# A change to a kernel

A Trainium2 kernel in raw Bass. Each change is traced through the code before it is run; then its result is given, and at the end why.

## The inputs

From the reference program:

~~~python
kernel_name = 'mk_gnn_resnorm_d4_gnn_r8_3b2ffe'
~~~

The reference program's inputs, by name, type and shape:

~~~text
x: float32 [6250, 256]
src: int32 [100000]
dst: int32 [100000]
edge_type_16: int32 [100000]
edge_type_8: int32 [100000]
L0_gnn_w1: float32 [256, 256]
L0_gnn_b1: float32 [256]
L0_gnn_g1: float32 [256]
L0_gnn_beta1: float32 [256]
L0_gnn_wr: float32 [256, 256]
L0_gnn_br: float32 [256]
L0_gnn_wroot: float32 [256, 256]
L0_gnn_w2: float32 [256, 256]
L0_gnn_b2: float32 [256]
L0_gnn_g2: float32 [256]
L0_gnn_beta2: float32 [256]
L1_gnn_W_rel: float32 [3, 8, 256, 256]
L1_gnn_W_root: float32 [3, 256, 256]
L1_gnn_bias: float32 [3, 256]
L2_gnn_relvectors: float32 [16, 256]
L2_gnn_w_ih: float32 [768, 256]
L2_gnn_w_hh: float32 [768, 256]
L2_gnn_b_ih: float32 [768]
L2_gnn_b_hh: float32 [768]
L3_gnn_W: float32 [256, 256]
L3_gnn_att_src: float32 [4, 64]
L3_gnn_att_dst: float32 [4, 64]
L3_gnn_bias: float32 [256]
L3_gnn_ln_gamma: float32 [256]
L3_gnn_ln_beta: float32 [256]
~~~

## The kernel

This version passes the check below. Parts that the changes do not touch are left out, as marked.

~~~python
from contextlib import ExitStack
import concourse.bass as bass
from concourse import mybir
F32 = mybir.dt.float32
BF16 = mybir.dt.bfloat16
I32 = mybir.dt.int32
ALU = mybir.AluOpType
ACT = mybir.ActivationFunctionType
AX = mybir.AxisListType.X
P = 128
N, D, E = 6250, 256, 100000
NT = -(-N // P)
NP = NT * P
LAST = N - (NT - 1) * P
EC = -(-E // P)
ELAST = E - (P - 1) * EC
TU = 7
TI = NT // TU
U = 16
HALF = U // 2
MAXCH = (P * EC + (NT + 1) * (P - 1)) // P
CI = -(-MAXCH // U)
NCH = CI * U
NB = NT + 1
SU = 16
SI = EC // SU
SREST = EC - SI * SU
# ... lines 28 to 31 left out
KD = D // P
# ... lines 33 to 38 left out
NPH = 8
assert NT == TU * TI and NCH == U * CI
class Link:
    def __init__(self, eng, sem):
        self.eng, self.sem, self.base, self.n = eng, sem, 0, 0
# ... lines 44 to 47 left out
    def enter(self, i, per_trip):
        self.outer, self.per_trip = self.base + self.n, per_trip
        self.base, self.n = self.outer + per_trip * i, 0
    def leave(self, trips):
        assert self.n == self.per_trip, self.n
        self.base, self.n = self.outer + self.per_trip * trips, 0
def program(nc, a, out):
    ctx = ExitStack()
    with ctx:
        def sb(name, shape, dt=F32):
            return ctx.enter_context(nc.sbuf_tensor(name, shape, dt))
        def sem(name):
            return ctx.enter_context(nc.semaphore(name))
        def dram(name, shape, dt=F32):
            return nc.dram_tensor(name, shape, dt, kind="Internal").ap()
        slots_d = dram("slots_d", [P * NCH, 4], I32)
# ... lines 64 to 67 left out
        X = sb("X", [P, NT, D])
        A = sb("A", [P, NT, W3])
        Y = sb("Y", [P, NT * D])
        Y3 = Y[:, :].rearrange("p (t d) -> p t d", d=D)
        edges = sb("edges", [P, 4, NCH], I32)
# ... lines 73 to 76 left out
        bucket_of = sb("bucket_of", [1, NCH], I32)
# ... lines 78 to 86 left out
        idx = sb("idx", [P, U], I32)
# ... lines 88 to 93 left out
        payload = gflat[:, 0:4 * EC].rearrange("p (e w) -> p e w", w=4).bitcast(I32)
        payload_f = gflat[:, 0:4 * EC].rearrange("p (e w) -> p e w", w=4)
        loaded = gflat[:, 0:4 * NCH].rearrange("p (c w) -> p c w", w=4).bitcast(I32)
        slot_row = gflat[:, 4 * EC:5 * EC].bitcast(I32)
        at0 = 5 * EC
        sc_idx = gflat[:, at0:at0 + SU].bitcast(I32)
        sc_pay = gflat[:, at0 + SU:at0 + 5 * SU].rearrange("p (u w) -> p u w", w=4).bitcast(I32)
# ... lines 101 to 104 left out
        chunk_no = aflat[:, 11 * EC:11 * EC + NCH]
        bucket_f = aflat[:, 12 * EC + 64:12 * EC + 64 + NCH]
# ... lines 107 to 112 left out
        wroot1 = Y[:, o1:o1 + L1 * KD * D].rearrange("p (l k d) -> p l k d", l=L1, k=KD)
# ... lines 114 to 143 left out
        w3 = Y[:, 0:KD * D].rearrange("p (k d) -> p k d", k=KD)
        o3 = KD * D
        att_s, att_t, bias3, gamma3, beta3 = (Y[:, o3 + k * D:o3 + (k + 1) * D] for k in range(5))
# ... lines 147 to 172 left out
        stats = sflat[:, 0:NT * 6].rearrange("p (t s) -> p t s", s=6)
        mv = sflat[:, NT * 6:NT * 8].rearrange("p (t s) -> p t s", s=2)
        mean_b, scale_b = stage[:, 0, :], stage[:, 1, :]
        out0 = oh[:, :, :].rearrange("p (s q) n -> p s (q n)", s=2)
        s_dve = sem("s_dve")
        s_pool = sem("s_pool")
        s_const = sem("s_const")
# ... lines 180 to 186 stand in the diff
        s_turn_w = sem("s_turn_w")
        s_wt = sem("s_wt")
        s_cnt = sem("s_cnt")
        s_tot = sem("s_tot")
        s_slot = sem("s_slot")
        s_blank = sem("s_blank")
        s_blank_d = sem("s_blank_d")
        s_sc = [sem(f"s_sc{k}") for k in range(2)]
# ... lines 195 to 198 left out
        s_turn = [sem(f"s_turn{k}") for k in range(NPH)]
        s_turned = [sem(f"s_turned{k}") for k in range(NPH)]
        s_prod = [sem(f"s_prod{k}") for k in range(NPH)]
        s_evac = [sem(f"s_evac{k}") for k in range(NPH)]
# ... lines 203 to 206 left out
        s_sq_used = sem("s_sq_used")
        s_h = sem("s_h")
        s_out0 = [sem(f"s_out0{k}") for k in range(2)]
        s_table = sem("s_table")
        s_var = sem("s_var")
        s_root = sem("s_root")
        s_acc0 = sem("s_acc0")
        s_x = sem("s_x")
        s_idx = [sem(f"s_idx{k}") for k in range(2)]
        s_g = [sem(f"s_g{k}") for k in range(U)]
        s_issue = sem("s_issue")
# ... lines 218 to 224 stand in the diff
        s_rel_act = sem("s_rel_act")
        s_rel_out = [sem(f"s_rel_out{k}") for k in range(2)]
        s_w2 = sem("s_w2")
        s_turn_w2 = sem("s_turn_w2")
        s_gru_w = sem("s_gru_w")
        s_rz = sem("s_rz")
# ... lines 231 to 234 left out
        s_w3 = sem("s_w3")
        s_att_row = sem("s_att_row")
        s_att_out = [sem(f"s_att_out{k}") for k in range(2)]
        s_logit = sem("s_logit")
        s_diag = sem("s_diag")
# ... lines 240 to 242 left out
        s_maxed = sem("s_maxed")
# ... lines 244 to 251 left out
        s_wr = sem("s_wr")
# ... lines 253 to 261 left out
        def all_rows(v):
            return v.rearrange("(o d) -> o d", o=1).broadcast_to([P, v.shape[0]])
        def over_tiles(v):
            return v.rearrange("p (o d) -> p o d", o=1).broadcast_to([P, NT, D])
        def tile_at(v, t, width=D):
            return v[:, bass.ds(t, 1), 0:width].rearrange("p o d -> p (o d)")
        def node_rows(table):
            return table.rearrange("(t p) d -> p t d", p=P)
        def before(j):
            return j if j == 0 else j - 1
        out_uses = [TI * ((TU + 1) // 2), TI * (TU // 2)]
        @block.sync
        def _(sp):
            sp.wait_ge(s_edge_pad, 4)
            for k, v in enumerate(edge_in):
                sp.dma_start(tmp(k, I32)[0:P - 1, :], v[0:(P - 1) * EC].rearrange("(p e) -> p e", e=EC))\
                    .then_inc(s_edge_in, 16)
                sp.dma_start(tmp(k, I32)[P - 1:P, 0:ELAST], v[(P - 1) * EC:E].rearrange("(o e) -> o e", o=1))\
                    .then_inc(s_edge_in, 16)
            for k, n in enumerate(mat0):
                sp.dma_start(nat0[:, k], a[n].rearrange("(b p) d -> p b d", p=P)).then_inc(s_w0, 16)
# ... lines 283 to 310 stand in the diff
                                 .rearrange("r p d -> p r d")).then_inc(s_wrel[layer], 16)
            load_wrel(0)
            load_wrel(1)
            for layer in range(L1):
# ... lines 315 to 328 stand in the diff
                sp.dma_start(nat2[:, k], a[n].rearrange("(b p) d -> p b d", p=P)).then_inc(s_w2, 16)
# ... lines 330 to 340 stand in the diff
                for j in range(TU):
                    sp.wait_ge(s_att_row, TU * i + j + 1)
                    sp.dma_start(att_d[bass.ds((TU * i + j) * P, P), :], att_row[:, j % 2, :])\
# ... lines 344 to 351 stand in the diff
            sp.wait_ge(s_out, 32)
        @block.gpsimd
        def _(pool):
            link = Link(pool, s_pool)
            pool.memset(tmp(0, I32), NT * P).then_inc(s_edge_pad, 1)
            for k in range(1, 4):
# ... lines 358 to 364 left out
            pool.iota(chunk_no, pattern=[[1, NCH]], base=0, channel_multiplier=0,
                      allow_small_or_imprecise_dtypes=True).then_inc(s_const, 1)
            pool.memset(ones[:, :], 1.0).then_inc(s_const, 1)
            pool.memset(X[:, NT - 1, :], 0.0).then_inc(s_x_pad, 1)
            link(pool.memset(blank, 0))
            pool.memset(blank.bitcast(F32)[:, :, 2:3], float(P)).then_inc(s_blank, 1)
            pool.wait_ge(s_slot, 1)
            pool.wait_ge(s_blank_d, 16)
            def scatter(k, s):
                pool.indirect_dma_start(
# ... lines 375 to 391 stand in the diff
            link(pool.tensor_copy(sc_pay[:, 0:SREST, :], payload[:, SU * SI:EC, :]))
            for k in range(SREST):
                scatter(k, s_scat)
            pool.wait_ge(s_scat, 16 * SREST)
            pool.dma_start(loaded, slots_d.rearrange("(p c) w -> p c w", p=P)).then_inc(s_edges, 16)
            def gathers(order, table, width, free, ahead):
                with pool.Fori(0, CI) as i:
                    for j in range(U):
                        if j % HALF == 0:
                            pool.wait_ge(s_idx[j // HALF], 16 * (CI * order + i + 1))
                        pool.wait_ge(free, ahead + U * i + j + 1)
                        pool.sem_inc(s_issue, 1)
                        pool.indirect_dma_start(
# ... lines 405 to 422 stand in the diff
        def _(act):
            def copy(o, v):
# ... lines 425 to 445 stand in the diff
            roots = [0]
            def root(v):
                roots[0] += 1
                act.wait_ge(s_var, roots[0])
                act.activation(v, v, ACT.Sqrt).then_inc(s_root, 1)
# ... lines 451 to 459 stand in the diff
            root(scale_b)
            act.wait_ge(s_h, 1)
            turn_tiles(1, lambda b, t: copy(stage[:, b, :], tile_at(Y3, t)))
            act.wait_ge(s_edges, 16)
            for w in range(4):
                act.copy(edges[:, w, :], loaded[:, :, w]).then_inc(s_planes, 1)
            act.wait_ge(s_add, U + NCH)
# ... lines 467 to 471 left out
            act.wait_ge(s_x, 1)
            for layer in range(L1):
                if layer:
                    act.wait_ge(s_add, U + NCH * (1 + layer))
                def rel_rows(i, j):
                    for q in (1, 3):
# ... lines 478 to 484 stand in the diff
                    turn_tiles(3, lambda b, t: copy(stage[:, b, :], tile_at(X, t)), rel_rows)
                else:
                    turn_tiles(3 + layer, lambda b, t: act.activation(stage[:, b, :], tile_at(A, t), ACT.Relu),
                               rel_rows)
            root(mv[:, :, 1])
            for k in range(2):
                for h in range(KD):
                    act.wait_ge(s_turn_w2, KD * k + h + 1)
                    copy(wt2[:, k, h, 0:512], ps[:, 2 * h, :])
                    copy(wt2[:, k, h, 512:G3], ps[:, 2 * h + 1, 0:G3 - 512]).then_inc(s_gru_w, 1)
            act.wait_ge(s_turn_w2, 2 * KD + 1)
            copy(relvec_t, ps[:, 4, 0:KD * R2].rearrange("p (k r) -> p k r", k=KD)).then_inc(s_gru_w, 1)
            act.wait_ge(s_turn_w2, 2 * KD + 2)
            copy(rel_gates[:, 0:512], ps[0:R2, 5, :])
# ... lines 499 to 505 stand in the diff
            with act.Fori(0, TI) as i:
                put2(i, 0)
# ... lines 508 to 515 stand in the diff
                    act.wait_ge(s_rz, TU * i + j + 1)
                    act.activation(gates, gates, ACT.Sigmoid).then_inc(s_gates, 1)
                    act.wait_ge(s_cand, TU * i + j + 1)
                    act.activation(nn, inn, ACT.Tanh).then_inc(s_tanh, 1)
            root(mv[:, :, 1])
            act.wait_ge(s_x, 3)
            turn_tiles(7, lambda b, t: copy(stage[:, b, :], tile_at(X, t)))
            with act.Fori(0, CI) as i:
                for j in range(U):
                    act.wait_ge(s_g[j], 16 * (CI * 5 + i + 1))
# ... lines 526 to 528 left out
                    ins.then_inc(s_diag, 1)
            act.wait_ge(s_shift, 1)
            act.activation(ex_l, t_l, ACT.Exp).then_inc(s_self, 1)
            with act.Fori(0, CI) as i:
# ... lines 533 to 541 left out
                        act.activation(wrow[:, j % 4, D:W3], lg[:, j % 4, 2, :], ACT.Exp).then_inc(s_ex, 1)
            root(mv[:, :, 1])
            root(mv[:, :, 1])
        @block.tensor
        def _(pe):
            pe.sem_inc(s_mm, U)
# ... lines 548 to 553 stand in the diff
                for b in range(KD):
                    for k in range(KD):
                        at = (b * KD + k) * P
                        ins = pe.transpose(ps[:, w, at:at + P], nat0[:, w, b, k * P:(k + 1) * P], ident[:, :])
                ins.then_inc(s_turn_w, 1)
# ... lines 559 to 565 stand in the diff
                    ins.then_inc(s_turn[ph], 1)
                with pe.Fori(0, TI) as i:
                    turn(i, 0)
# ... lines 569 to 575 stand in the diff
                    ins = pe.matmul(o, turned[:, b, k * P:(k + 1) * P], w[:, k, :], start=(k == 0), stop=(k == KD - 1))
# ... lines 577 to 583 stand in the diff
                pe.wait_ge(s_y, k + 1)
                pe.matmul(ps[:, 4, 0:D], ones[:, :], Y3[:, 0, :], start=True, stop=False, skip_group_check=True)
                with pe.Fori(0, (NT - 1) // 8) as i:
                    for j in range(8):
                        ins = pe.matmul(ps[:, 4, 0:D], ones[:, :], tile_at(Y3, 8 * i + j + 1), start=False,
                                        stop=(j == 7), skip_group_check=True)
                pe.drain().then_inc(s_sum, 1)
                pe.wait_ge(s_sq, NT * k + 1)
                pe.matmul(ps[:, 5, 0:D], ones[:, :], turned[:, 0, :], start=True, stop=False,
                          skip_group_check=True).then_inc(s_sq_used, 1)
                for j in range(1, TU):
                    pe.wait_ge(s_sq, NT * k + j + 1)
                    pe.matmul(ps[:, 5, 0:D], ones[:, :], turned[:, j % 2, :], start=False, stop=(j == TU - 1),
                              skip_group_check=True).then_inc(s_sq_used, 1)
                with pe.Fori(1, TI) as i:
                    for j in range(TU):
                        pe.wait_ge(s_sq, NT * k + TU * i + j + 1)
                        pe.matmul(ps[:, 5, 0:D], ones[:, :], turned[:, j % 2, :], start=False, stop=(j == TU - 1),
                                  skip_group_check=True).then_inc(s_sq_used, 1)
                pe.drain().then_inc(s_sum, 1)
            def sums(order, width):
                with pe.Fori(0, CI) as i:
                    for j in range(U):
                        c = NCH * order + U * i + j
                        pe.wait_ge(s_oh, c + 1)
                        pe.wait_ge(s_g[j], 16 * (CI * order + i + 1))
                        pe.wait_ge(s_add, U + c - BANKS + 1)
                        pe.matmul(ps[:, j % BANKS, 0:width], oh[:, j % OHS, :], g[:, j, 0:width],
                                  start=True, stop=True).then_inc(s_mm, 1)
            pe.wait_ge(s_cnt, 1)
            pe.matmul(ps[:, 5, 0:NB], upper, cnt_b, start=True, stop=True)
            pe.matmul(ps[:, 5, 64:64 + NB], ones[:, :], cnt_b, start=True, stop=True).then_inc(s_tot, 1)
            pe.wait_ge(s_wt, 4)
# ... lines 617 to 651 stand in the diff
            for w in range(2):
                for k in range(KD):
                    if w:
                        pe.wait_ge(s_gru_w, k + 1)
                    for b in range(nb2):
                        ins = pe.transpose(ps[:, 2 * k + b // 4, b % 4 * P:(b % 4 + 1) * P],
# ... lines 658 to 663 left out
            for o, lo, hi in ((ps[0:R2, 5, :], 0, 512), (ps[0:R2, 6, 0:G3 - 512], 512, G3)):
                for k in range(KD):
                    ins = pe.matmul(o, relvec_t[:, k, :], wt2[:, 0, k, lo:hi], start=(k == 0), stop=(k == KD - 1))
            ins.then_inc(s_turn_w2, 1)
            pe.wait_ge(s_gru_w, 2 * KD + 2)
            sums(4, D + R2)
# ... lines 670 to 676 stand in the diff
                                     ident[:, :])
                pe.transpose(ps[0:R2, 4 + j % 2, 0:P], cstage[:, j % 2, :], ident[:, :]).then_inc(s_turn[6], 1)
            with pe.Fori(0, TI) as i:
                turn2(i, 0)
                for j in range(TU):
# ... lines 682 to 689 stand in the diff
                        pe.matmul(rz, x_k, wt2[:, 0, k, 0:512], start=(k == 0), stop=False)
                        pe.matmul(rz, h_k, wt2[:, 1, k, 0:512], start=False, stop=False)
                    pe.matmul(rz, cturned[:, b, :], rel_gates[:, 0:512], start=False, stop=True)
                    for k in range(KD):
                        pe.matmul(inp, turned[:, b, k * P:(k + 1) * P], wt2[:, 0, k, 512:G3], start=(k == 0), stop=False)
                    pe.matmul(inp, cturned[:, b, :], rel_gates[:, 512:G3], start=False, stop=True)
                    for k in range(KD):
# ... lines 697 to 709 stand in the diff
                    pe.wait_ge(s_diag, U + c + 1)
                    pe.wait_ge(s_miss, c + 1)
                    pe.wait_ge(s_red, U + c - BANKS + 1)
                    o = ps[:, j % BANKS, :]
                    pe.matmul(o, ones[:, :], diag[:, j % 2].rearrange("p h e -> p (h e)"), start=True, stop=False)
                    pe.matmul(o, miss[:, j % OHS, :], big_ident[:, :, :].rearrange("p h e -> p (h e)"),
# ... lines 716 to 718 left out
            with pe.Fori(0, CI) as i:
                for k in range(U + 4):
# ... lines 721 to 724 left out
                    if 1 <= k <= U:
                        j = k - 1
                        t = pe.value_load(bucket_of[0:1, bass.ds(U * i + j, 1)], min_val=0, max_val=NT - 1)
# ... lines 728 to 731 left out
                    if k >= 4:
                        j = k - 4
                        pe.wait_ge(s_wr, U + U * i + j + 1)
                        pe.wait_ge(s_add3, U + U * i + j - BANKS + 1)
                        pe.matmul(ps[:, j % BANKS, 0:W3], ohb[:, j % OHB, :], wrow[:, j % 4, :], start=True, stop=True)\
                            .then_inc(s_mm3, 1)
        @block.vector
        def _(dve):
            link = Link(dve, s_dve)
            dve.sem_inc(s_add, U)
            dve.sem_inc(s_red, U)
# ... lines 743 to 748 stand in the diff
            link(dve.tensor_scalar(ident[:, :], col[:, :], prow, None, ALU.is_equal))
            for h in range(H):
                ins = dve.tensor_scalar(big_ident[:, h, :], ident[:, :], BIG, None, ALU.mult)
            ins.then_inc(s_ident, 1)
            dst_i, src_i, rel_i, typ_i, int_w = (tmp(k, I32) for k in range(5))
            bucket, node, work, rank, pos = (tmp(k) for k in range(5, 10))
# ... lines 755 to 761 left out
            link(dve.tensor_copy(payload[:, :, 0], src_i))
# ... lines 763 to 765 left out
            link(dve.scalar_tensor_tensor(payload[:, :, 1], node, float(NP), work, ALU.mult, ALU.add))
            link(dve.memset(pos, 0.0))
            with dve.Fori(0, NB) as b:
                link.enter(b, 5)
                link(dve.tensor_scalar(work, bucket, iota_b[:, bass.ds(b, 1)], None, ALU.is_equal))
                link(dve.tensor_tensor_scan(rank, work, work, 0.0, ALU.add, ALU.max))
                link(dve.tensor_scalar(cnt_b[:, bass.ds(b, 1)], rank[:, EC - 1:EC], 1.0, None, ALU.mult))
                link(dve.tensor_tensor(rank, rank, work, ALU.mult))
                link(dve.tensor_tensor(pos, pos, rank, ALU.add))
                link.leave(NB)
            dve.sem_inc(s_cnt, 1)
# ... lines 777 to 786 left out
            with dve.Fori(0, NB) as b:
                link.enter(b, 2)
                link(dve.tensor_scalar(work, bucket, iota_b[:, bass.ds(b, 1)], base_b[:, bass.ds(b, 1)],
                                       ALU.is_equal, ALU.mult))
                link(dve.tensor_tensor(pos, pos, work, ALU.add))
                link.leave(NB)
# ... lines 793 to 797 left out
            dve.scalar_tensor_tensor(slot_row, node, float(NCH), work, ALU.mult, ALU.add).then_inc(s_slot, 1)
            bf, cn = bucket_f[0:1, :], chunk_no[0:1, :]
            link(dve.memset(bf, 0.0))
            with dve.Fori(0, NT - 1) as b:
                link.enter(b, 1)
                link(dve.scalar_tensor_tensor(bf, cn, end_b[0:1, bass.ds(b, 1)], bf, ALU.is_ge, ALU.add))
                link.leave(NT - 1)
            link(dve.tensor_copy(bucket_of[0:1, :], bf))
# ... lines 806 to 814 stand in the diff
                dve.sem_inc(s_var, 1)
                dve.wait_ge(s_root, roots[0])
                link(dve.reciprocal(v, v))
            def batch_norm(k, gamma, beta):
                link(dve.tensor_scalar(Y3[:, NT - 1, :], Y3[:, NT - 1, :], pmask, None, ALU.mult))
                dve.sem_inc(s_y, 1)
                dve.wait_ge(s_sum, 2 * k + 1)
                link(dve.tensor_scalar(mean_b, ps[:, 4, 0:D], 1.0 / N, None, ALU.mult))
                link(dve.tensor_tensor(Y3, Y3, over_tiles(mean_b), ALU.subtract))
                link(dve.tensor_scalar(Y3[:, NT - 1, :], Y3[:, NT - 1, :], pmask, None, ALU.mult))
                dve.sem_inc(s_dev, 1)
                dve.wait_ge(s_sum, 2 * k + 2)
                link(dve.tensor_scalar(scale_b, ps[:, 5, 0:D], 1.0 / N, EPS, ALU.mult, ALU.add))
# ... lines 828 to 831 left out
            def layer_norm(v):
                with dve.Fori(0, TI) as i:
                    link.enter(i, 1)
# ... lines 835 to 837 left out
                    link.leave(TI)
# ... lines 839 to 848 left out
                with dve.Fori(0, TI) as i:
                    link.enter(i, 1)
                    for j in range(TU):
                        t = TU * i + j
                        ins = dve.tensor_scalar(tile_at(v, t), tile_at(v, t), mv[:, bass.ds(t, 1), 0],
                                                mv[:, bass.ds(t, 1), 1], ALU.subtract, ALU.mult)
                    link(ins)
                    link.leave(TI)
            def sums(order, with_types=False):
                def one_hot(i, j):
                    c = NCH * order + U * i + j
                    dve.wait_ge(s_mm, U + c - OHS + 1)
                    if with_types:
                        dve.tensor_scalar(g[:, j, D:D + R2], col[:, 0:R2], edges_f[:, 3, bass.ds(U * i + j, 1)],
                                          None, ALU.is_equal)
                    dve.tensor_scalar(oh[:, j % OHS, :], col[:, :], edges_f[:, 2, bass.ds(U * i + j, 1)],
                                      None, ALU.is_equal).then_inc(s_oh, 1)
                with dve.Fori(0, CI) as i:
                    one_hot(i, 0)
                    one_hot(i, 1)
                    for j in range(U):
                        if j + 2 < U:
                            one_hot(i, j + 2)
                        c = NCH * order + U * i + j
                        t = dve.value_load(bucket_of[0:1, bass.ds(U * i + j, 1)], min_val=0, max_val=NT - 1)
                        dve.wait_ge(s_mm, U + c + 1)
# ... lines 875 to 878 left out
                        dve.tensor_tensor(tile_at(A, t), tile_at(A, t), ps[:, j % BANKS, 0:D], ALU.add)\
                            .then_inc(s_add, 1)
                dve.wait_ge(s_add, U + NCH * (order + 1))
            dve.wait_ge(s_rows0, 16 * 7)
            evacuate(0, lambda i, j: dve.tensor_tensor(tile_at(Y3, TU * i + j), ps[:, j % 2, 0:D], B1, ALU.add))
            batch_norm(0, G1, BETA1)
# ... lines 885 to 895 stand in the diff
            batch_norm(1, G2, BETA2)
# ... lines 897 to 903 stand in the diff
                    for q in (0, 2):
# ... lines 905 to 919 stand in the diff
            link(dve.memset(A2, 0.0))
            link(dve.memset(counts, 0.0))
            dve.sem_inc(s_x, 1)
            sums(4, True)
            dve.wait_ge(s_w2, 80)
            link(dve.tensor_tensor(b_ih[:, 0:512], b_ih[:, 0:512], b_hh[:, 0:512], ALU.add))
            with dve.Fori(0, TI) as i:
# ... lines 927 to 937 stand in the diff
                    dve.wait_ge(s_tanh, t + 1)
                    link(dve.tensor_tensor(hn, tile_at(X, t), nn, ALU.subtract))
                    link(dve.tensor_tensor(hn, hn, gates[:, D:2 * D], ALU.mult))
                    link(dve.tensor_tensor(hn, hn, nn, ALU.add))
                    dve.tensor_tensor(tile_at(X, t), tile_at(X, t), hn, ALU.add).then_inc(s_gru, 1)
                    dve.wait_ge(s_gru, t + 1)
# ... lines 944 to 956 stand in the diff
                        link(dve.tensor_tensor(att_tmp, ps[:, b, 0:D], v, ALU.mult))
                        link(dve.tensor_reduce(tile_at(o, t, H), att_tmp.rearrange("p (h f) -> p h f", h=H),
                                               AX, ALU.add))
                    link(dve.tensor_scalar(att_row[:, b, D:W3], tile_at(src_l, t, H), 1.0, None, ALU.mult))
                    dve.sem_inc(s_att_row, 1)
                    dve.sem_inc(s_evac[7], 1)
                link.leave(TI)
            dve.sem_inc(s_logit, 1)
            link(dve.tensor_copy(max_l, src_l))
            def misses(i, j):
                dve.wait_ge(s_spread, U + U * i + j - OHS + 1)
                dve.tensor_scalar(miss[:, j % OHS, :], col[:, :], edges_f[:, 2, bass.ds(U * i + j, 1)], -1.0,
                                  ALU.is_equal, ALU.add).then_inc(s_miss, 1)
            with dve.Fori(0, CI) as i:
                misses(i, 0)
                misses(i, 1)
                for j in range(U):
                    if j + 2 < U:
                        misses(i, j + 2)
# ... lines 976 to 987 stand in the diff
            link(dve.tensor_tensor(t_l, src_l, dst_l, ALU.add))
            link(dve.scalar_tensor_tensor(t_l, t_l, 0.2, t_l, ALU.mult, ALU.max))
            link(dve.tensor_tensor(t_l, t_l, m_l, ALU.subtract))
            dve.sem_inc(s_shift, 1)
            dve.wait_ge(s_self, 1)
            link(dve.tensor_copy(A[:, :, D:W3], ex_l))
# ... lines 994 to 997 left out
            dve.sem_inc(s_acc0, 1)
            with dve.Fori(0, CI) as i:
                link.enter(i, 2 * U)
                for k in range(U + 5):
                    if k < U:
                        c = U * i + k
                        dve.wait_ge(s_mm3, U + c - OHB + 1)
                        dve.tensor_scalar(ohb[:, k % OHB, :], col[:, :], edges_f[:, 2, bass.ds(c, 1)], None,
                                          ALU.is_equal).then_inc(s_ohb, 1)
                    if 2 <= k < U + 2:
                        j, c = k - 2, U * i + k - 2
                        dve.wait_ge(s_dm, U + c + 1)
                        dve.wait_ge(s_g[j], 16 * (CI * 6 + i + 1))
# ... lines 1011 to 1015 left out
                    if 3 <= k < U + 3:
# ... lines 1017 to 1019 left out
                        dve.tensor_tensor(wrow[:, j % 4, 0:D].rearrange("p (h f) -> p h f", h=H),
                                          g[:, j, 0:D].rearrange("p (h f) -> p h f", h=H), ex, ALU.mult)\
                            .then_inc(s_wr, 1)
                    if k >= 5:
                        j, c = k - 5, U * i + k - 5
                        t = dve.value_load(bucket_of[0:1, bass.ds(c, 1)], min_val=0, max_val=NT - 1)
# ... lines 1026 to 1029 left out
                link.leave(CI)
            dve.wait_ge(s_add3, U + NCH)
# ... lines 1032 to 1035 left out
            link(dve.tensor_tensor(A2, A2, X[:, :, :], ALU.add))
# ... lines 1037 to 1039 left out
            link(dve.scalar_tensor_tensor(X[:, :, :], A2, 0.0, X[:, :, :], ALU.max, ALU.add))
            layer_norm(X)
            dve.sem_inc(s_x, 1)
_INS = ["x", "src", "dst", "edge_type_16", "edge_type_8"] + [f"L0_gnn_{n}" for n in (
    "w1", "b1", "g1", "beta1", "wr", "br", "wroot", "w2", "b2", "g2", "beta2")] + [
    "L1_gnn_W_rel", "L1_gnn_W_root", "L1_gnn_bias"] + [f"L2_gnn_{n}" for n in (
        "relvectors", "w_ih", "w_hh", "b_ih", "b_hh")] + [f"L3_gnn_{n}" for n in (
            "W", "att_src", "att_dst", "bias", "ln_gamma", "ln_beta")]
def kernel(**inputs):
# ... lines 1049 to 1057 left out
    out = nc.dram_tensor("out", (N, D), F32, kind="ExternalOutput").ap()
# ... lines 1059 to 1061 left out
~~~

## The check

Each version is built for the chip and then run in the instruction-level simulator with its race detector on. The run must end, and the outputs must be finite and agree with the reference within bounds. A version can fail by a data race, a semaphore race, a deadlock, NaN or inf, wrong values, a read of memory that it has not written, or a refusal by the build. The simulator fills memory that was never written with NaN and refuses most reads of bytes that still belong to an earlier tile.

## Change 1, to the kernel above

~~~diff
--- before.py
+++ after.py
@@ -180,7 +180,6 @@
         s_ident = sem("s_ident")
         s_edge_in = sem("s_edge_in")
         s_edge_pad = sem("s_edge_pad")
-        s_x_in = sem("s_x_in")
         s_x_pad = sem("s_x_pad")
         s_w0 = sem("s_w0")
         s_rows0 = sem("s_rows0")
@@ -218,7 +217,6 @@
         s_oh = sem("s_oh")
         s_mm = sem("s_mm")
         s_add = sem("s_add")
-        s_w1 = sem("s_w1")
         s_wrel = [sem(f"s_wrel{k}") for k in range(L1)]
         s_rel_mm = sem("s_rel_mm")
         s_rel_dve = sem("s_rel_dve")
@@ -283,28 +281,27 @@
             for k, n in enumerate(vec0):
                 sp.dma_start(rows0[:, k, :], all_rows(a[n])).then_inc(s_rows0, 16)
             sp.wait_ge(s_x_pad, 1)
-            sp.dma_start(X[:, 0:NT - 1, :], node_rows(a["x"][0:(NT - 1) * P, :])).then_inc(s_x_in, 16)
-            sp.dma_start(X[0:LAST, NT - 1, :], a["x"][(NT - 1) * P:N, :]).then_inc(s_x_in, 16)
+            sp.dma_start(X[:, 0:NT - 1, :], node_rows(a["x"][0:(NT - 1) * P, :])).then_inc(s_out0[0], 16)
+            sp.dma_start(X[0:LAST, NT - 1, :], a["x"][(NT - 1) * P:N, :]).then_inc(s_out0[1], 16)
             sp.wait_ge(s_blank, 1)
             sp.dma_start(slots_d.rearrange("(p c) w -> p c w", p=P), blank).then_inc(s_blank_d, 16)
             with sp.Fori(0, TI) as i:
                 for j in range(TU):
-                    sp.wait_ge(s_evac[1], TU * i + j + 1)
+                    sp.wait_ge(s_evac[1], 1 + TU * i + j + 1)
                     sp.dma_start(rows_d[bass.ds((TU * i + j) * P, P), :], out0[:, j % 2, :])\
                         .then_inc(s_out0[j % 2], 16)
-            def sweep_indices(order, word):
+            def sweep_indices(order, word, used, ahead):
                 with sp.Fori(0, CI) as i:
                     for h in range(2):
-                        for k in range(HALF * h, HALF * (h + 1)):
-                            sp.wait_ge(s_g[k], 16 * (CI * order + i))
+                        sp.wait_ge(used, ahead + U * i + HALF * (h + 1))
                         sp.dma_start(idx[:, HALF * h:HALF * (h + 1)],
                                      edges[:, word, bass.ds(U * i + HALF * h, HALF)]).then_inc(s_idx[h], 16)
             sp.wait_ge(s_planes, 4)
-            sweep_indices(0, 0)
+            sweep_indices(0, 0, s_mm, 0)
             sp.wait_ge(s_x, 1)
-            sp.dma_start(wroot1, a["L1_gnn_W_root"].rearrange("l (k p) d -> p l k d", p=P)).then_inc(s_w1, 16)
+            sp.dma_start(wroot1, a["L1_gnn_W_root"].rearrange("l (k p) d -> p l k d", p=P)).then_inc(s_rel_out[0], 16)
             sp.dma_start(bias1, a["L1_gnn_bias"].rearrange("(o l) d -> o l d", o=1).broadcast_to([P, L1, D]))\
-                .then_inc(s_w1, 16)
+                .then_inc(s_rel_out[1], 16)
             def load_wrel(layer):
                 for k in range(KD):
                     sp.dma_start(wrel[layer % 2][:, k], a["L1_gnn_W_rel"][layer, :, k * P:(k + 1) * P, :]
@@ -315,14 +312,14 @@
                 with sp.Fori(0, TI) as i:
                     for j in range(TU):
                         done = 2 * (NT * layer + TU * i + j + 1)
-                        sp.wait_ge(s_rel_dve, done)
-                        sp.wait_ge(s_rel_act, done)
+                        sp.wait_ge(s_rel_dve, 1 + done)
+                        sp.wait_ge(s_rel_act, 1 + done)
                         sp.dma_start(rel_d.rearrange("(r n) d -> n r d", r=R1)[bass.ds((TU * i + j) * P, P), :, :],
                                      rel_out[:, j % 2]).then_inc(s_rel_out[j % 2], 16)
                 if layer + 2 < L1:
-                    sp.wait_ge(s_prod[3 + layer], NT)
+                    sp.wait_ge(s_prod[3 + layer], 1 + NT)
                     load_wrel(layer + 2)
-                sweep_indices(1 + layer, 1)
+                sweep_indices(1 + layer, 1, s_mm, NCH * (1 + layer))
             sp.wait_ge(s_x, 2)
             sp.dma_start(node_rows(rows_d), X[:, :, :]).then_inc(s_table, 16)
             for k, n in enumerate(["L2_gnn_w_ih", "L2_gnn_w_hh"]):
@@ -330,11 +327,11 @@
             sp.dma_start(b_ih, all_rows(a["L2_gnn_b_ih"])).then_inc(s_w2, 16)
             sp.dma_start(b_hh, all_rows(a["L2_gnn_b_hh"])).then_inc(s_w2, 16)
             sp.dma_start(relvec, a["L2_gnn_relvectors"]).then_inc(s_w2, 16)
-            sweep_indices(4, 0)
+            sweep_indices(4, 0, s_mm, NCH * 4)
             sp.wait_ge(s_x, 3)
-            sp.dma_start(w3, a["L3_gnn_W"].rearrange("(k p) d -> p k d", p=P)).then_inc(s_w3, 16)
-            for v, n in ((att_s, "L3_gnn_att_src"), (att_t, "L3_gnn_att_dst")):
-                sp.dma_start(v, all_rows(a[n].rearrange("h f -> (h f)"))).then_inc(s_w3, 16)
+            sp.dma_start(w3, a["L3_gnn_W"].rearrange("(k p) d -> p k d", p=P)).then_inc(s_att_out[0], 16)
+            sp.dma_start(att_s, all_rows(a["L3_gnn_att_src"].rearrange("h f -> (h f)"))).then_inc(s_att_out[1], 16)
+            sp.dma_start(att_t, all_rows(a["L3_gnn_att_dst"].rearrange("h f -> (h f)"))).then_inc(s_w3, 16)
             for v, n in ((bias3, "L3_gnn_bias"), (gamma3, "L3_gnn_ln_gamma"), (beta3, "L3_gnn_ln_beta")):
                 sp.dma_start(v, all_rows(a[n])).then_inc(s_w3, 16)
             with sp.Fori(0, TI) as i:
@@ -344,8 +341,9 @@
                         .then_inc(s_att_out[j % 2], 16)
             sp.wait_ge(s_logit, 1)
             sp.dma_start(node_rows(src_logit_d), src_l).then_inc(s_table, 16)
-            sweep_indices(5, 0)
-            sweep_indices(6, 0)
+            sweep_indices(5, 0, s_diag, 0)
+            sp.wait_ge(s_diag, U + NCH)
+            sweep_indices(6, 0, s_wr, 0)
             sp.wait_ge(s_x, 4)
             sp.dma_start(node_rows(out[0:(NT - 1) * P, :]), X[:, 0:NT - 1, :]).then_inc(s_out, 16)
             sp.dma_start(out[(NT - 1) * P:N, :], X[0:LAST, NT - 1, :]).then_inc(s_out, 16)
@@ -375,17 +373,20 @@
                     out=slots_d, out_offset=bass.IndirectOffsetOnAxis(ap=sc_idx[:, k:k + 1], axis=0),
                     in_=sc_pay[:, k, :], in_offset=None).then_inc(s, 16)
             half = SU // 2
-            with pool.Fori(0, SI) as i:
-                link.enter(i, 4)
+            def stage_edges(at, h):
+                link(pool.tensor_copy(sc_idx[:, half * h:half * (h + 1)], slot_row[:, bass.ds(at, half)]))
+                link(pool.tensor_copy(sc_pay[:, half * h:half * (h + 1), :], payload[:, bass.ds(at, half), :]))
+                pool.sem_inc(s_issue, 1)
+                for k in range(half * h, half * (h + 1)):
+                    scatter(k, s_sc[h])
+            stage_edges(0, 0)
+            stage_edges(half, 1)
+            with pool.Fori(1, SI) as i:
+                link.enter(i - 1, 4)
                 for h in range(2):
                     pool.wait_ge(s_sc[h], 16 * half * i)
-                    at = SU * i + half * h
-                    link(pool.tensor_copy(sc_idx[:, half * h:half * (h + 1)], slot_row[:, bass.ds(at, half)]))
-                    link(pool.tensor_copy(sc_pay[:, half * h:half * (h + 1), :], payload[:, bass.ds(at, half), :]))
-                    pool.sem_inc(s_issue, 1)
-                    for k in range(half):
-                        scatter(half * h + k, s_sc[h])
-                link.leave(SI)
+                    stage_edges(SU * i + half * h, h)
+                link.leave(SI - 1)
             for h in range(2):
                 pool.wait_ge(s_sc[h], 16 * half * SI)
             link(pool.tensor_copy(sc_idx[:, 0:SREST], slot_row[:, SU * SI:EC]))
@@ -405,18 +406,18 @@
                             out=g[:, j, 0:width], out_offset=None, in_=table,
                             in_offset=bass.IndirectOffsetOnAxis(ap=idx[:, j:j + 1], axis=0)).then_inc(s_g[j], 16)
             for b in range(2):
-                pool.wait_ge(s_out0[b], 16 * out_uses[b])
+                pool.wait_ge(s_out0[b], 16 * (1 + out_uses[b]))
             gathers(0, rows_d, D, s_mm, 0)
             for layer in range(L1):
                 for b in range(2):
-                    pool.wait_ge(s_rel_out[b], 16 * (layer + 1) * out_uses[b])
+                    pool.wait_ge(s_rel_out[b], 16 * (1 + (layer + 1) * out_uses[b]))
                 gathers(1 + layer, rel_d, D, s_mm, NCH * (1 + layer))
             pool.wait_ge(s_table, 16)
             gathers(4, rows_d, D, s_mm, NCH * 4)
             pool.wait_ge(s_table, 32)
             gathers(5, src_logit_d, H, s_diag, 0)
             for b in range(2):
-                pool.wait_ge(s_att_out[b], 16 * out_uses[b])
+                pool.wait_ge(s_att_out[b], 16 * (1 + out_uses[b]))
             pool.wait_ge(s_diag, U + NCH)
             gathers(6, att_d, W3, s_wr, 0)
         @block.scalar
@@ -425,21 +426,23 @@
                 return act.activation(o, v, ACT.Copy)
             act.sem_inc(s_diag, U)
             act.sem_inc(s_ohts, U)
+            for s in s_turned + [s_rel_act]:
+                act.sem_inc(s, 1)
             for k in range(4):
                 act.wait_ge(s_turn_w, k + 1)
                 copy(wt[:, k].rearrange("p k (b o) -> p k b o", b=KD),
                      ps[:, k, :].rearrange("p (b k o) -> p k b o", b=KD, k=KD)).then_inc(s_wt, 1)
             def turn_tiles(ph, staged, extra=None, begin=0):
                 def put(i, j):
-                    act.wait_ge(s_turn[ph], TU * i + before(j))
+                    act.wait_ge(s_turn[ph], 1 + TU * i + before(j))
                     staged(j % 2, TU * i + j).then_inc(s_stage[ph], 1)
                 with act.Fori(0, TI) as i:
                     put(i, 0)
                     for j in range(TU):
                         if j + 1 < TU:
                             put(i, j + 1)
-                        act.wait_ge(s_turn[ph], TU * i + j + 1)
-                        act.wait_ge(s_prod[ph], TU * i + before(j))
+                        act.wait_ge(s_turn[ph], 1 + TU * i + j + 1)
+                        act.wait_ge(s_prod[ph], 1 + TU * i + before(j))
                         copy(turned[:, j % 2, :], ps[:, 6 + j % 2, 0:D]).then_inc(s_turned[ph], 1)
                         if extra:
                             extra(i, j)
@@ -451,9 +454,10 @@
             def squares(k):
                 with act.Fori(0, TI) as i:
                     for j in range(TU):
-                        act.wait_ge(s_sq_used, NT * k + TU * i + before(j))
+                        act.wait_ge(s_sq_used, 1 + NT * k + TU * i + before(j))
                         act.activation(turned[:, j % 2, :], tile_at(Y3, TU * i + j), ACT.Square).then_inc(s_sq, 1)
-            act.wait_ge(s_x_in, 32)
+            for b in range(2):
+                act.wait_ge(s_out0[b], 16)
             turn_tiles(0, lambda b, t: copy(stage[:, b, :], tile_at(X, t)))
             act.wait_ge(s_dev, 1)
             squares(0)
@@ -478,7 +482,7 @@
                         act.wait_ge(s_rel_mm, 4 * (NT * layer + TU * i + j) + q + 1)
                         if q == 1:
                             act.wait_ge(s_rel_out[j % 2], 16 * (
-                                out_uses[j % 2] * layer + ((TU + 1) // 2 if j % 2 == 0 else TU // 2) * i + j // 2))
+                                1 + out_uses[j % 2] * layer + ((TU + 1) // 2 if j % 2 == 0 else TU // 2) * i + j // 2))
                         copy(rel_out[:, j % 2, 2 * q:2 * q + 2, :].rearrange("p r d -> p (r d)"), ps[:, q, :])\
                             .then_inc(s_rel_act, 1)
                 if layer == 0:
@@ -499,7 +503,7 @@
             copy(rel_gates[:, 512:G3], ps[0:R2, 6, 0:G3 - 512]).then_inc(s_gru_w, 1)
             act.wait_ge(s_add, U + NCH * 5)
             def put2(i, j):
-                act.wait_ge(s_turn[6], TU * i + before(j))
+                act.wait_ge(s_turn[6], 1 + TU * i + before(j))
                 copy(stage[:, j % 2, :], tile_at(A, TU * i + j))
                 copy(cstage[:, j % 2, :], tile_at(counts, TU * i + j, R2))
                 copy(stage2[:, j % 2, :], tile_at(X, TU * i + j)).then_inc(s_stage[6], 1)
@@ -508,8 +512,8 @@
                 for j in range(TU):
                     if j + 1 < TU:
                         put2(i, j + 1)
-                    act.wait_ge(s_turn[6], TU * i + j + 1)
-                    act.wait_ge(s_prod[6], TU * i + before(j))
+                    act.wait_ge(s_turn[6], 1 + TU * i + j + 1)
+                    act.wait_ge(s_prod[6], 1 + TU * i + before(j))
                     copy(turned[:, j % 2, :], ps[:, 6 + j % 2, 0:D])
                     copy(turned2[:, j % 2, :], ps[:, 6 + j % 2, D:2 * D])
                     copy(cturned[:, j % 2, :], ps[0:R2, 4 + j % 2, 0:P]).then_inc(s_turned[6], 1)
@@ -548,6 +552,8 @@
             pe.sem_inc(s_spread, U)
             pe.sem_inc(s_dm, U)
             pe.sem_inc(s_mm3, U)
+            for s in s_turn + s_prod + [s_sq_used]:
+                pe.sem_inc(s, 1)
             pe.wait_ge(s_ident, 1)
             pe.wait_ge(s_w0, 64)
             for w in range(4):
@@ -559,7 +565,7 @@
             def turn_tiles(ph, products):
                 def turn(i, j):
                     pe.wait_ge(s_stage[ph], TU * i + j + 1)
-                    pe.wait_ge(s_turned[ph], TU * i + before(j))
+                    pe.wait_ge(s_turned[ph], 1 + TU * i + before(j))
                     for k in range(KD):
                         ins = pe.transpose(ps[:, 6 + j % 2, k * P:(k + 1) * P], stage[:, j % 2, k * P:(k + 1) * P],
                                            ident[:, :])
@@ -569,7 +575,7 @@
                     for j in range(TU):
                         if j + 1 < TU:
                             turn(i, j + 1)
-                        pe.wait_ge(s_turned[ph], TU * i + j + 1)
+                        pe.wait_ge(s_turned[ph], 1 + TU * i + j + 1)
                         products(i, j)
             def product(o, b, w):
                 for k in range(KD):
@@ -577,7 +583,7 @@
                 return ins
             def one_product(ph, w):
                 def products(i, j):
-                    pe.wait_ge(s_evac[ph], TU * i + before(j))
+                    pe.wait_ge(s_evac[ph], 1 + TU * i + before(j))
                     product(ps[:, j % 2, 0:D], j % 2, wt[:, w]).then_inc(s_prod[ph], 1)
                 turn_tiles(ph, products)
             def sum_nodes(k):
@@ -617,35 +623,35 @@
             one_product(0, 0)
             sum_nodes(0)
             def two_products(i, j):
-                pe.wait_ge(s_evac[1], TU * i + before(j))
+                pe.wait_ge(s_evac[1], 1 + TU * i + before(j))
                 product(ps[:, j % 2, 0:D], j % 2, wt[:, 1])
                 product(ps[:, 2 + j % 2, 0:D], j % 2, wt[:, 2]).then_inc(s_prod[1], 1)
             turn_tiles(1, two_products)
-            pe.wait_ge(s_evac[1], NT)
+            pe.wait_ge(s_evac[1], 1 + NT)
             sums(0, D)
             pe.wait_ge(s_add, U + NCH)
             one_product(2, 3)
             sum_nodes(1)
-            pe.wait_ge(s_w1, 32)
+            pe.wait_ge(s_rel_out[0], 16)
             for layer in range(L1):
                 w = wrel[layer % 2].rearrange("p k r d -> p k (r d)")
                 def rel_products(i, j):
                     t = NT * layer + TU * i + j
                     for q in range(4):
                         if q % 2:
-                            pe.wait_ge(s_rel_act, 2 * t)
+                            pe.wait_ge(s_rel_act, 1 + 2 * t)
                         else:
-                            pe.wait_ge(s_rel_dve, 2 * t)
+                            pe.wait_ge(s_rel_dve, 1 + 2 * t)
                         for k in range(KD):
                             ins = pe.matmul(ps[:, q, :], turned[:, j % 2, k * P:(k + 1) * P],
                                             w[:, k, q * 512:(q + 1) * 512], start=(k == 0), stop=(k == KD - 1))
                         ins.then_inc(s_rel_mm, 1)
-                    pe.wait_ge(s_evac[3 + layer], TU * i + j)
+                    pe.wait_ge(s_evac[3 + layer], 1 + TU * i + j)
                     product(ps[:, 4, 0:D], j % 2, wroot1[:, layer]).then_inc(s_prod[3 + layer], 1)
                 pe.wait_ge(s_wrel[layer], 32)
                 turn_tiles(3 + layer, rel_products)
-                pe.wait_ge(s_rel_act, 2 * NT * (layer + 1))
-                pe.wait_ge(s_rel_dve, 2 * NT * (layer + 1))
+                pe.wait_ge(s_rel_act, 1 + 2 * NT * (layer + 1))
+                pe.wait_ge(s_rel_dve, 1 + 2 * NT * (layer + 1))
                 sums(1 + layer, D)
                 pe.wait_ge(s_add, U + NCH * (2 + layer))
             pe.wait_ge(s_w2, 80)
@@ -670,7 +676,7 @@
             pe.wait_ge(s_add, U + NCH * 5)
             def turn2(i, j):
                 pe.wait_ge(s_stage[6], TU * i + j + 1)
-                pe.wait_ge(s_turned[6], TU * i + before(j))
+                pe.wait_ge(s_turned[6], 1 + TU * i + before(j))
                 for v, at in ((stage, 0), (stage2, D)):
                     for k in range(KD):
                         pe.transpose(ps[:, 6 + j % 2, at + k * P:at + (k + 1) * P], v[:, j % 2, k * P:(k + 1) * P],
@@ -682,8 +688,8 @@
                     if j + 1 < TU:
                         turn2(i, j + 1)
                     b = j % 2
-                    pe.wait_ge(s_turned[6], TU * i + j + 1)
-                    pe.wait_ge(s_evac[6], TU * i + before(j))
+                    pe.wait_ge(s_turned[6], 1 + TU * i + j + 1)
+                    pe.wait_ge(s_evac[6], 1 + TU * i + before(j))
                     rz, inp, hid = ps[:, b, :], ps[:, 2 + b, 0:D], ps[:, 2 + b, D:2 * D]
                     for k in range(KD):
                         x_k, h_k = turned[:, b, k * P:(k + 1) * P], turned2[:, b, k * P:(k + 1) * P]
@@ -697,13 +703,13 @@
                         ins = pe.matmul(hid, turned2[:, b, k * P:(k + 1) * P], wt2[:, 1, k, 512:G3],
                                         start=(k == 0), stop=(k == KD - 1))
                     ins.then_inc(s_prod[6], 1)
-            pe.wait_ge(s_w3, 96)
+            pe.wait_ge(s_att_out[0], 16)
             pe.wait_ge(s_gru, NT)
             def att_products(i, j):
-                pe.wait_ge(s_evac[7], TU * i + before(j))
+                pe.wait_ge(s_evac[7], 1 + TU * i + before(j))
                 product(ps[:, j % 2, 0:D], j % 2, w3).then_inc(s_prod[7], 1)
             turn_tiles(7, att_products)
-            pe.wait_ge(s_evac[7], NT)
+            pe.wait_ge(s_evac[7], 1 + NT)
             with pe.Fori(0, CI) as i:
                 for j in range(U):
                     c = U * i + j
@@ -743,6 +749,8 @@
             dve.sem_inc(s_e, U)
             dve.sem_inc(s_wr, U)
             dve.sem_inc(s_add3, U)
+            for s in s_evac + [s_rel_dve, s_maxed]:
+                dve.sem_inc(s, 1)
             dve.wait_ge(s_const, 5)
             dve.tensor_scalar(upper, col[:, :], prow, None, ALU.is_gt)
             dve.tensor_scalar(pmask, prow, float(LAST), None, ALU.is_lt)
@@ -806,9 +814,9 @@
             def evacuate(ph, take):
                 with dve.Fori(0, TI) as i:
                     for j in range(TU):
-                        dve.wait_ge(s_prod[ph], TU * i + j + 1)
+                        dve.wait_ge(s_prod[ph], 1 + TU * i + j + 1)
                         take(i, j).then_inc(s_evac[ph], 1)
-                dve.wait_ge(s_evac[ph], NT)
+                dve.wait_ge(s_evac[ph], 1 + NT)
             roots = [0]
             def root(v):
                 roots[0] += 1
@@ -885,11 +893,11 @@
             dve.sem_inc(s_h, 1)
             def take1(i, j):
                 dve.tensor_tensor(tile_at(A, TU * i + j), ps[:, 2 + j % 2, 0:D], BR, ALU.add)
-                dve.wait_ge(s_out0[j % 2], 16 * (((TU + 1) // 2 if j % 2 == 0 else TU // 2) * i + j // 2))
+                dve.wait_ge(s_out0[j % 2], 16 * (1 + ((TU + 1) // 2 if j % 2 == 0 else TU // 2) * i + j // 2))
                 return dve.tensor_copy(out0[:, j % 2, :], ps[:, j % 2, 0:D])
             evacuate(1, take1)
             for b in range(2):
-                dve.wait_ge(s_out0[b], 16 * out_uses[b])
+                dve.wait_ge(s_out0[b], 16 * (1 + out_uses[b]))
             dve.wait_ge(s_planes, 4)
             sums(0)
             evacuate(2, lambda i, j: dve.tensor_tensor(tile_at(Y3, TU * i + j), ps[:, j % 2, 0:D], B2, ALU.add))
@@ -897,7 +905,7 @@
             link(dve.scalar_tensor_tensor(X[:, :, :], X[:, :, :], 2.0, Y3, ALU.mult, ALU.add))
             layer_norm(X)
             dve.sem_inc(s_x, 1)
-            dve.wait_ge(s_w1, 32)
+            dve.wait_ge(s_rel_out[1], 16)
             for layer in range(L1):
                 def take_rel(i, j):
                     t = NT * layer + TU * i + j
@@ -905,15 +913,15 @@
                         dve.wait_ge(s_rel_mm, 4 * t + q + 1)
                         if q == 0:
                             dve.wait_ge(s_rel_out[j % 2], 16 * (
-                                out_uses[j % 2] * layer + ((TU + 1) // 2 if j % 2 == 0 else TU // 2) * i + j // 2))
+                                1 + out_uses[j % 2] * layer + ((TU + 1) // 2 if j % 2 == 0 else TU // 2) * i + j // 2))
                         dve.tensor_copy(rel_out[:, j % 2, 2 * q:2 * q + 2, :].rearrange("p r d -> p (r d)"),
                                         ps[:, q, :]).then_inc(s_rel_dve, 1)
-                    dve.wait_ge(s_prod[3 + layer], TU * i + j + 1)
+                    dve.wait_ge(s_prod[3 + layer], 1 + TU * i + j + 1)
                     return dve.tensor_tensor(tile_at(A, TU * i + j), ps[:, 4, 0:D], bias1[:, layer, :], ALU.add)
                 with dve.Fori(0, TI) as i:
                     for j in range(TU):
                         take_rel(i, j).then_inc(s_evac[3 + layer], 1)
-                dve.wait_ge(s_evac[3 + layer], NT)
+                dve.wait_ge(s_evac[3 + layer], 1 + NT)
                 sums(1 + layer)
             link(dve.scalar_tensor_tensor(X[:, :, :], A2, 0.0, X[:, :, :], ALU.max, ALU.add))
             layer_norm(X)
@@ -927,11 +935,11 @@
                 link.enter(i, 4 * TU)
                 for j in range(TU):
                     t, b = TU * i + j, j % 2
-                    dve.wait_ge(s_prod[6], t + 1)
+                    dve.wait_ge(s_prod[6], 1 + t + 1)
                     dve.tensor_tensor(gates, ps[:, b, :], b_ih[:, 0:512], ALU.add).then_inc(s_rz, 1)
                     dve.tensor_tensor(hn, ps[:, 2 + b, D:2 * D], b_hh[:, 512:G3], ALU.add)
                     dve.tensor_tensor(inn, ps[:, 2 + b, 0:D], b_ih[:, 512:G3], ALU.add).then_inc(s_evac[6], 1)
-                    dve.wait_ge(s_evac[6], t + 1)
+                    dve.wait_ge(s_evac[6], 1 + t + 1)
                     dve.wait_ge(s_gates, t + 1)
                     link(dve.tensor_tensor(hn, hn, gates[:, 0:D], ALU.mult))
                     dve.tensor_tensor(inn, inn, hn, ALU.add).then_inc(s_cand, 1)
@@ -944,13 +952,14 @@
                 link.leave(TI)
             layer_norm(X)
             dve.sem_inc(s_x, 1)
-            dve.wait_ge(s_w3, 96)
+            dve.wait_ge(s_w3, 64)
+            dve.wait_ge(s_att_out[1], 16)
             with dve.Fori(0, TI) as i:
                 link.enter(i, 5 * TU)
                 for j in range(TU):
                     t, b = TU * i + j, j % 2
-                    dve.wait_ge(s_prod[7], t + 1)
-                    dve.wait_ge(s_att_out[b], 16 * (((TU + 1) // 2 if b == 0 else TU // 2) * i + j // 2))
+                    dve.wait_ge(s_prod[7], 1 + t + 1)
+                    dve.wait_ge(s_att_out[b], 16 * (1 + ((TU + 1) // 2 if b == 0 else TU // 2) * i + j // 2))
                     dve.tensor_scalar(tile_at(A, t), ps[:, b, 0:D], 1.0, None, ALU.mult)
                     dve.tensor_copy(att_row[:, b, 0:D], ps[:, b, 0:D])
                     for v, o in ((att_t, dst_max), (att_s, src_l)):
@@ -976,12 +985,12 @@
                     c = U * i + j
                     t = dve.value_load(bucket_of[0:1, bass.ds(c, 1)], min_val=0, max_val=NT - 1)
                     dve.wait_ge(s_spread, U + c + 1)
-                    dve.wait_ge(s_maxed, c)
+                    dve.wait_ge(s_maxed, 1 + c)
                     dve.tensor_reduce(red, ps[:, j % BANKS, :].rearrange("p (h e) -> p h e", h=H), AX, ALU.max)\
                         .then_inc(s_red, 1)
                     dve.wait_ge(s_red, U + c + 1)
                     dve.tensor_tensor(tile_at(max_l, t, H), tile_at(max_l, t, H), red, ALU.max).then_inc(s_maxed, 1)
-            dve.wait_ge(s_maxed, NCH)
+            dve.wait_ge(s_maxed, 1 + NCH)
             dst_l, m_l = dst_max[:, :, 0:H], dst_max[:, :, H:2 * H]
             link(dve.tensor_tensor(max_l, max_l, dst_l, ALU.add))
             link(dve.scalar_tensor_tensor(m_l, max_l, 0.2, max_l, ALU.mult, ALU.max))
~~~

### Trace

1. Hunks, in order.
- Declarations: `s_x_in` and `s_w1` go.
- Sync: the X loads count on `s_out0[0]` and `s_out0[1]`; `sweep_indices` waits on `used` instead of `s_g`; wroot1 and bias1 count on `s_rel_out[0]` and `s_rel_out[1]`; w3, att_s and att_t move to `s_att_out[0]`, `s_att_out[1]` and `s_w3`; the `s_evac[1]`, `s_rel_*` and `s_prod` waits gain 1; a wait on `s_diag` precedes sweep 6.
- Pool: the first scatter trip is peeled into `stage_edges`; three final waits gain 16.
- Scalar, tensor, vector: one initial increment each on `s_turned`, `s_rel_act`; `s_turn`, `s_prod`, `s_sq_used`; `s_evac`, `s_rel_dve`, `s_maxed`. Their waits gain 1.

2. Sizes. NT = 49, TU = 7, TI = 7, U = 16, HALF = 8. EC = 782, SI = 48, SREST = 14. `out_uses` = [28, 21].

3. Is each bias raised by the engine that later increments the semaphore? `s_turned` and `s_rel_act` are incremented by scalar copies, `s_turn`, `s_prod` and `s_sq_used` by tensor instructions, `s_evac`, `s_rel_dve` and `s_maxed` by vector. The sem_inc stands at the head of each stream, so value 1 is always the bias and never a product. No second engine competes.

4. Does every wait on a biased name move?
- `s_turn`: scalar `put`, the copy wait and `put2` all have 1+.
- `s_turned`: `turn`, `turn2` and both j+1 waits have it.
- `s_prod`: scalar waits in phases 0-5, 7 and 6; `evacuate`; `take_rel`; vector phases 6 and 7; and sync's `s_prod[3 + layer], 1 + NT`.
- `s_evac`: one_product, two_products, rel_products, phase 6, att_products, the totals `1 + NT`, vector's own waits and sync's `1 + TU * i + j + 1`.
- `s_rel_act` and `s_rel_dve`: sync `1 + done`, tensor `1 + 2 * t`, totals `1 + 2 * NT * (layer + 1)`.
- `s_sq_used`: only `squares`. `s_maxed`: `1 + c` and `1 + NCH`.

A missed one would release a buffer one step early; none is missing among the printed lines. The left-out lines are untouched and cannot be inspected.

5. One trip by hand, phase 0. i=0, j=0: put waits `s_turn[0]` >= 1 (bias). Tensor turn(0,0) waits stage 1 and turned 1, and `s_turn` becomes 2. Scalar copy waits 1+0+1 = 2, prod >= 1, and turned becomes 2. Tensor product waits turned 2 and evac 1, and prod becomes 2. Vector waits 2, and evac becomes 2. Trip 3, j=2: put waits 1+21+1 = 23, which is 22 transposes, exactly tile 21+0, the former user of stage[:,0]. Last, j=6, i=6: evac ends at 50 = 1+49. The counts shift uniformly.

6. Can the X-load wait be met by other increments? `act.wait_ge(s_out0[b], 16)` needs 16 on each. The other source is the rows_d DMA, issued after `s_evac[1]` >= 2. That needs phase 1 products, which need scalar's phase 1 copies, later on the scalar stream than this wait. So the 16 can only come from X. Vector's take1 at i=0, j=0 waits 16*(1+0); at i=3, j=5 it waits 16*(1+9+2) = 192, X plus 11 odd uses. At most one DMA per semaphore is in flight. Totals are 16*29 and 16*22 for pool and vector, matching.

7. wroot1 and bias1. Tensor reads wroot1 after `s_rel_out[0]` >= 16; vector reads bias1 after `s_rel_out[1]` >= 16. Does a rel_d DMA on either count get ahead? Sync needs `s_rel_dve` >= 3 and `s_rel_act` >= 3, hence tensor products past the tensor wait. Parity 1 also needs take_rel(0,1), past vector's wait. Vector never reads wroot1 in printed code, and its release of X goes through tensor's products. Layer 2 last: pool waits 16*(1+3*28), which equals 1 load plus three layers if L1 is 3 (orders 1 to 3 before order 4 agree).

8. Attention loads. `s_w3` now carries att_t, bias3, gamma3 and beta3: 4*16 = 64, and vector waits 64. att_s is on `s_att_out[1]`, awaited at 16 by vector before the loop. w3 is on `s_att_out[0]`, awaited at 16 by tensor. An att_d DMA needs `s_att_row`, which needs `s_prod[7]`, which follows tensor's wait; on parity 1 it also follows vector's. The buffer waits at 16*(1+...) and pool's 16*(1+28) and 16*(1+21) match. The DMA page's rule that two DMAs in flight must not share a count for a partial wait is kept: `s_w3` is waited only in full, and each reused count has one DMA outstanding.

9. The risky hunk: idx reuse. idx half h may be overwritten only when trip i-1's eight gathers have read it. `used` = `s_mm`, bias 16. For order 0, i=0 the waits are for 8 and 16: both open, and idx is fresh. i=1, h=0: 24, i.e. 8 matmuls; each followed `pe.wait_ge(s_g[j], ...)`, so gathers 0..7 have finished. h=1: 32, all 16. Order 1, i=0, h=0: NCH+8, i.e. matmuls up to NCH-8, the first half of the last trip. Sound.

10. Could the sweep now starve? Index DMA i needs matmuls of trip i-1 only, which need idx of trip i-1, so there is no cycle. `s_idx[h]` is raised for trip i+1 only after gathers of trip i, past pool's wait, so that count is not crossed.

11. Order 5 uses `s_diag` with bias 16: the first trip is open at once. Are order 4's gathers finished? `sp.wait_ge(s_logit, 1)` precedes, and vector reaches it after sums(4), which waited all adds, hence all matmuls and gathers. Trip 1, h=0 waits 24: 8 diags, each after its `s_g[j]`. Order 6 uses `s_wr`, biased 16 and open at once; the added `sp.wait_ge(s_diag, U + NCH)` closes order 5. Later trips: `s_wr` rises after vector's wait on `s_g[j]` at 16*(CI*6+i+1). Vector's k loop runs to U+4 inside each trip, so trip i-1 finishes without idx i.

12. Did sync's old `s_g` waits protect something else? The rows_d rewrite follows `s_x` >= 2, which comes after the sums; the rel_d rewrite needs scalar and vector work of the next layer, itself past the add totals. Both stay ordered.

13. Pool peel. stage_edges(0,0) and (8,1) make 4 links. Fori(1,48): enter(i-1,4) gives base outer+4*(i-1), so 0 extra at i=1; four links per trip satisfy the assert; leave(47) adds 188. Total 192, as 48 trips before. Waits at i=1: 16*8 = 128, exactly the peeled scatters. Row at i=1: 16 and 24. Last: 752 and 760, ending at 768; the rest is 14. `scatter(k)` ranges 0..7 and 8..15, as before. The final wait 128*48 matches. `bass.ds(0, 8)` takes a plain integer, and `i - 1` is plain expression arithmetic like `c - OHS + 1`.

14. Weighing. No new buffer or operand shape appears, and the removed names have no printed reader left. The riskiest access is the idx overwrite at the changes of order; the `s_logit` wait and `sp.wait_ge(s_diag, U + NCH)` close it, with `pe.wait_ge(s_g[j], ...)` inside. Residual doubt lies in unprinted waits and in how the detector treats shared DMA counts. The forecast is a pass.

Verdict before the run: it passes the check (chance of passing: 92 in 100).

### Result

The version passed the check.

## Why change 1 passed

A near version failed with a data race:

~~~text
RaceCondition: Single-core race (core 0)
WRITE(idx) without proper synchronization with prior op READ(idx) that updates s_g0 to 4992, but this WRITE only waited on s_g0 >= 4976. The current op is SDMA packets on HWDGE queue of SP (qSPDynamicHW) engines 0,1,2,3,4,5,6,7,8,9,10,11,12,13,14,15 (#912 on engine 0).
Prior Instruction I-1718 :  PL DMACopy out=[dt.float32@g_set:[[4352, 128], [1, 4]]] in=[dt.float32@src_logit_d_set:[[4, 6272], [1, 4]], dt.int32@idx_set:[[16, 128], [1, 1]], R[Pool_last_index_1716]] queue=qPoolDynamic mode=Copy oob_is_err=True cce_op=AluOpType.bypass single_packet=False ant_dge_precooked=False  update:S[s_g0]+=16
[cut]
~~~

From that version to this one:

~~~diff
--- before.py
+++ after.py
@@ -343,4 +343,5 @@
             sp.dma_start(node_rows(src_logit_d), src_l).then_inc(s_table, 16)
             sweep_indices(5, 0, s_diag, 0)
+            sp.wait_ge(s_diag, U + NCH)
             sweep_indices(6, 0, s_wr, 0)
             sp.wait_ge(s_x, 4)
~~~

The easiest place to break is the hand-over of `idx` from sweep 5 to sweep 6. `sweep_indices(6, 0, s_wr, 0)` first waits for `s_wr` at 8 and 16. Vector raises `s_wr` by U = 16 at the start, so both waits are open and protect nothing. The kept line is `sp.wait_ge(s_diag, U + NCH)`: 848 means 832 diagonals, each made after scalar's wait on `s_g[j]` for order 5, so every gather has read its indices.

The near version lacks only that line. Its last waits in sweep 5 are for `s_diag` at 824 and 832, that is 808 and 816 diagonals, which reach trip 50 only. Trip 50 proves `s_g0` at 16 * (260 + 51) = 4976, the value the message reports. Order 5's last gather on `s_g0`, I-1718, which reads `src_logit_d` through `idx`, raises it to 4992 = 16 * 312. The SP write had no wait covering that read.

Before the change, `sp.wait_ge(s_g[k], 16 * (CI * order + i))` asked for 4992 directly at order 6, trip 0. The rule comes from the code and the message. The skill's DMA page agrees that the completion semaphore is what orders two DMAs. No chip run is shown.

The trace in hindsight. The forecast was right. Step 11 decided it: it saw that `s_wr` is open at once and named the added `s_diag` wait as what closes order 5; step 9 covered the sweeps that share `s_mm`. One slip, in step 1: "w3, att_s and att_t move to" lists att_t with `s_w3`, but att_t counted on `s_w3` before; only w3 and att_s moved, which is why 96 became 64. Step 4 leaves unprinted waits open and step 7 takes L1 as 3 from the order numbers. The pass settles, for the simulator, the doubts about unprinted waits and about how the detector treats shared DMA counts.

To carry over. When buffer-reuse waits move from DMA counts to a consumer's semaphore with an initial credit, check each point where the loop switches to a different semaphore: the new credit proves nothing about the previous sweep's last reads, so a wait on the old semaphore's final value is needed, unless another wait already covers those reads, as `sp.wait_ge(s_logit, 1)` does between sweeps 4 and 5.
